# A change to a kernel

A Trainium2 kernel in raw Bass. Each change is traced through the code before it is run; then its result is given, and at the end why.

## The inputs

The reference program's inputs, by name, type and shape:

~~~text
x: float32 [64, 128, 256]
ctx_1024: float32 [64, 128, 256]
g_xattn: float32 [2]
g_ffn: float32 [2]
L0_xattn_W_qkv: float32 [256, 768]
L0_xattn_W_proj: float32 [256, 256]
L0_xattn_b_proj: float32 [256]
L0_ffn_router_w: float32 [8, 256]
L0_ffn_w1: float32 [8, 256, 1024]
L0_ffn_b1: float32 [8, 1024]
L0_ffn_w2: float32 [8, 1024, 256]
L0_ffn_b2: float32 [8, 256]
L1_xattn_wq: float32 [256, 256]
L1_xattn_wk: float32 [256, 256]
L1_xattn_wv: float32 [256, 256]
L1_xattn_wo: float32 [256, 256]
L1_ffn_gate_W: float32 [256, 4]
L1_ffn_gate_b: float32 [4]
L1_ffn_W1: float32 [4, 256, 256]
L1_ffn_b1: float32 [4, 256]
L1_ffn_g1: float32 [4, 256]
L1_ffn_be1: float32 [4, 256]
L1_ffn_W2: float32 [4, 256, 256]
L1_ffn_b2: float32 [4, 256]
L1_ffn_g2: float32 [4, 256]
L1_ffn_be2: float32 [4, 256]
~~~

## The kernel

This version passes the check below. Parts that the changes do not touch are left out, as marked.

~~~python
from contextlib import ExitStack
import concourse.bass as bass
from concourse import mybir
P = 128
ALU = mybir.AluOpType
ACT = mybir.ActivationFunctionType
AX_X = mybir.AxisListType.X
F32 = mybir.dt.float32
F32R = mybir.dt.float32r
BF16 = mybir.dt.bfloat16
I32 = mybir.dt.int32
U32 = mybir.dt.uint32
LN_EPS = 1e-5
class At:
    def __init__(self, pair, off, span=2):
        if isinstance(pair, int):
            pair, off = 0, span * pair + off
        self.pair, self.off, self.span = pair, off, span
    def __add__(self, n):
        return At(self.pair, self.off + n, self.span)
    def __sub__(self, n):
        return At(self.pair, self.off - n, self.span)
    @property
    def known(self):
        return isinstance(self.pair, int)
    @property
    def begun(self):
        return not self.known or self.off >= 0
    @property
    def at_edge(self):
        return self.known and self.off >= 0
    @property
    def parity(self):
        return self.off % 2
    def times(self, n, plus=0):
        return self.pair * (self.span * n) + (self.off * n + plus)
    def ring(self, count, n, plus=0):
        assert self.known or self.span % count == 0
        return self.pair * (self.span // count * n) + ((self.off // count) * n + plus)
    def within(self, count):
        return not self.known or 0 <= self.off < count
class Signal:
    def __init__(self, sem, per=1, base=0):
        self.sem, self.per, self.base = sem, per, base
    def after(self, batches):
        return Signal(self.sem, self.per, self.base + batches * self.per)
    def of(self, b):
        return self.sem
    def at(self, b, nth=None):
        return b.times(self.per, self.base + (self.per if nth is None else nth))
class Arrival:
    def __init__(self, sems, per=1, base=0):
        self.sems, self.per, self.base = sems, per, base
    def after(self, batches):
        return Arrival(self.sems, self.per, self.base + batches // len(self.sems) * 16 * self.per)
    def of(self, b):
        return self.sems[b.off % len(self.sems)]
    def at(self, b):
        return b.ring(len(self.sems), 16 * self.per, self.base + 16 * self.per)
# ... lines 60 to 73 left out
def flamingo_gated(nc, x, ctx_in, consts, gates, wq, wk, wv, wp, b_proj, router, w1_0, b1_0, w2_0, b2_0,
                   gate_w, gate_w_first, w1_1, w1_first_1, b2_1, g1_1, be1_1, w2_1, g2_1, be2_1, out):
    B, S, D = x.shape
    C = D // P
    H = 16
    DH = D // H
    N = B * S
    E0 = w1_0.shape[0]
    F0 = b1_0.shape[2] * P
    FC = F0 // P
    CAP = -(-3 * N // (2 * E0))
    G = 256
    GT = G // P
    BLOCKS = CAP // G
    NH = (N - E0) // G + E0
    OUT_BLOCKS = (E0 - 1) * BLOCKS + NH
    E1 = w1_1.shape[2]
    SOFT = float(DH) ** -0.5
    HP = 4
    FAR = float(1 << 20)
    assert S == P and C == 2 and DH == 16 and CAP % G == 0 and B % 8 == 0
    LEAD, TAIL, WARM, SPAN = 4, (13, 6), 16, 8
    CH = 4
    ATTENTION_WORDS = 18432
    QK_AT, PROB_AT = 7950, 12558
    PARTS = 4
    ZERO_PARTS = 12
    LAST_WEIGHTS, LAST_SPLIT = 2, 7
    F_AFTER = 67
    FIRST_WEIGHTS, FIRST_SPLIT, SPLIT_PARTS = 1, 5, 8
    assert E0 * CAP // P % ZERO_PARTS == 0
    es = ExitStack()
    with es:
        def sb(name, shape, dt=F32):
            return es.enter_context(nc.sbuf_tensor(name, shape, dt))
        def sem(name):
            return es.enter_context(nc.semaphore(name))
        def signal(name, per=1):
            return Signal(sem(name), per)
        def arrival(name, per=1, ring=2):
            return Arrival([sem(f"{name}_{n}") for n in range(ring)], per)
        x1_d = nc.dram_tensor("x1_d", (B, S, D), F32, kind="Internal").ap()
        x2_d = nc.dram_tensor("x2_d", (B, S, D), F32, kind="Internal").ap()
        x3_d = nc.dram_tensor("x3_d", (B, S, D), F32, kind="Internal").ap()
        slots_d = nc.dram_tensor("slots_d", (E0 * CAP, D), F32, kind="Internal").ap()
        eo_d = nc.dram_tensor("eo_d", (OUT_BLOCKS * G, D), F32, kind="Internal").ap()
        ps = es.enter_context(nc.psum_tensor("ps", [P, 8, 512], F32))
# ... lines 121 to 134 left out
        at = 288
# ... lines 136 to 163 left out
        def psb(name, shape, dt=F32):
            return phase.enter_context(nc.sbuf_tensor(name, shape, dt))
# ... lines 166 to 273 left out
        b2_hl = psb("b2_hl", [P, E1, D], F32R)
        ones2 = psb("ones2", [P, P], F32R)
# ... lines 276 to 278 left out
        be2_in = psb("be2_in", [P, D])
# ... lines 280 to 298 left out
        gw8_t = psb("gw8_t", [P, 2, P])
        h_st = psb("h_st", [P, E1, 6])
# ... lines 301 to 314 left out
        def signals(prefix, arrivals, counts):
            named = {name: arrival(prefix + name, per) for name, per in arrivals.items()}
            named.update({name: signal(prefix + name, per) for name, per in counts.items()})
            return named
# ... lines 319 to 329 left out
        y1 = {k: v if k in only_second else v.after(B) for k, v in attention.items()}
# ... lines 331 to 353 left out
        def pick(t, b):
            if b.known:
                return t[b.off]
            v = t[bass.ds(b.times(1), 1)]
            return v.rearrange("a p n -> p (a n)") if len(t.shape) == 3 else v.rearrange("a p t n -> p (a t) n")
        def token(t, b, n=1):
            return t[:, b.off:b.off + n] if b.known else t[:, bass.ds(b.times(1), n)]
        def chunk(b):
            assert b.off % CH == 0 and b.span % CH == 0
            return At(b.pair, b.off // CH, b.span // CH)
        def row(t, b):
            if b.known:
                return t[b.off]
            return t[bass.ds(b.times(1), 1)].rearrange("a p n -> p (a n)")
        block = es.enter_context(nc.Block())
        @block.sync
        def _(sp):
# ... lines 371 to 376 left out
            def expert_at(g):
                return sp.value_load(expert_of[0:1, g.off:g.off + 1], min_val=0, max_val=E0 - 1) if g.off else 0
            def block_at(g):
                return sp.value_load(block_of[0:1, g.off:g.off + 1], min_val=0, max_val=E0 * BLOCKS - 1) if g.off else 0
            def out_at(g):
                return sp.value_load(out_of[0:1, g.off:g.off + 1], min_val=0, max_val=OUT_BLOCKS - 1) if g.off else 0
            def weights(g):
                if (g - 2).begun:
                    sp.wait_ge(z["wh_done"].of(g - 2), z["wh_done"].at(g - 2))
                    sp.wait_ge(z["wl_done"].of(g - 2), z["wl_done"].at(g - 2))
                e = bass.ds(expert_at(g), 1)
                raw = w_raws[g.parity]
                sp.dma_start(raw[:, 0:C * F0], w1_0[e].rearrange("e p c f -> p (e c f)")).then_inc(z["w_came"].of(g), 16)
                sp.dma_start(raw[:, C * F0:2 * C * F0], w2_0[e].rearrange("e p c f -> p (e c f)")).then_inc(z["w_came"].of(g), 16)
                if (g - 3).begun:
                    sp.wait_ge(z["eo_done"].of(g - 3), z["eo_done"].at(g - 3))
                sp.dma_start(b1_in[:, g.off % 3, :], b1_0[e].rearrange("e p c -> p (e c)")).then_inc(z["w_came"].of(g), 16)
                sp.dma_start(b2_in[:, g.off % 3, :], b2_0[e].rearrange("e p c -> p (e c)")).then_inc(z["w_came"].of(g), 16)
            def layer1_weights():
                sp.wait_ge(s_padded, 3)
                for dst, src in ((w1f, w1_1), (w2f, w2_1), (gw_in, gate_w), (gw_first, gate_w_first), (w1_first, w1_first_1), (b2_raw, b2_1), (g1_in, g1_1),
                                 (be1_in, be1_1), (g2_in, g2_1), (be2_in, be2_1)):
                    sp.dma_start(dst[0:E1] if dst is be2_in else dst[:], src).then_inc(s_fw, 16)
            def attention_weights(n):
                for dst, src in ((w_q, wq), (w_k, wk), (w_vp, wv)):
                    sp.dma_start(dst[:], src[n]).then_inc(s_w[n], 16)
            def fstep(s):
                b = s + 4
                if b.within(B):
                    if (b - 8).begun:
                        sp.wait_ge(f["summed"].of(b - 8), f["summed"].at(b - 8))
                    if s.known and s.off < B + TAIL[1] - F_AFTER:
                        sp.wait_ge(y1["x1_stored"].of(b), y1["x1_stored"].at(b))
                    sp.dma_start(x3[:, b.off % 8, :], row(x3_d, b)).then_inc(f["x3_came"].of(b), 16)
                b = s - 4
                if b.within(B):
                    sp.wait_ge(f["mix"].of(b), f["mix"].at(b))
                    sp.dma_start(row(out, b), x4[:, b.parity, :]).then_inc(f["x4_stored"].of(b), 16)
            for n in range(2):
# ... lines 416 to 422 left out
                def step(s):
# ... lines 424 to 439 left out
                    if b.within(B):
                        sp.wait_ge(y["x1_done"].of(b), y["x1_done"].at(b))
                        sp.dma_start(row(dst_d, b), x1[:, b.off % 4, :]).then_inc(y["x1_stored"].of(b), 16)
                    if n == 0 and s.known and 0 <= s.off < ZERO_PARTS:
# ... lines 444 to 465 left out
                    def slots(g):
                        if (g - 3).begun:
                            sp.wait_ge(z["g_turned"].of(g - 3), z["g_turned"].at(g - 3))
                        sp.dma_start(xg[:, g.off % 3], slots_v[bass.ds(block_at(g), 1)].rearrange("g p t d -> p (g t) d"))\
                            .then_inc(z["xg_came"].of(g), 16)
# ... lines 471 to 491 left out
        def _(pool):
            def carrier():
                nc.gpsimd.tensor_tensor(pool_tick[:], neg_half[0:1], neg_half[0:1], ALU.mult)
# ... lines 495 to 499 left out
            def fstep(s):
                b = s - 2
                if b.within(B):
                    st = f["k_rstd"]
                    pool.wait_ge(f["k_stats"].of(b), f["k_stats"].at(b))
                    if (b - 1).begun:
                        pool.wait_ge(f["u_done"].of(b - 1), f["u_done"].at(b - 1))
                    nc.gpsimd.tensor_tensor(k_rs[:, 0, :], k_mv[:, :, 1], eps.to_broadcast([P, E1]), ALU.add).then_inc(st.sem, 1)
                    pool.wait_ge(st.of(b), st.at(b, 1))
                    nc.gpsimd.tensor_tensor(k_rs[:, 1, :], k_rs[:, 0, :], neg_half.to_broadcast([P, E1]), ALU.pow).then_inc(st.sem, 1)
                    pool.wait_ge(f["gwt_done"].of(b), f["gwt_done"].at(b))
                    pool.wait_ge(st.of(b), st.at(b, 2))
                    nc.gpsimd.tensor_tensor(k_rw[:], k_rs[:, 1, :], gw8[:, b.parity, 0:E1], ALU.mult).then_inc(st.sem, 1)
                b = s + 1
                if b.within(B):
                    st = f["rstd"]
                    pool.wait_ge(f["st"].of(b), f["st"].at(b))
                    if (b - 1).begun:
                        pool.wait_ge(f["xf_done"].of(b - 1), f["xf_done"].at(b - 1))
                    nc.gpsimd.tensor_tensor(frs[:, 0:1], fmv[:, 1:2], eps, ALU.add).then_inc(st.sem, 1)
                    pool.wait_ge(st.of(b), st.at(b, 1))
                    nc.gpsimd.tensor_tensor(frs[:, 1:2], frs[:, 0:1], neg_half, ALU.pow).then_inc(st.sem, 1)
                    pool.wait_ge(st.of(b), st.at(b, 2))
                    nc.gpsimd.tensor_tensor(frs[:, 2:3], fmv[:, 0:1], frs[:, 1:2], ALU.mult).then_inc(st.sem, 1)
                    pool.wait_ge(st.of(b), st.at(b, 3))
                    nc.gpsimd.tensor_tensor(frs[:, 3:4], frs[:, 2:3], neg_one, ALU.mult).then_inc(st.sem, 1)
                b = s - 1
                if b.within(B):
                    pool.wait_ge(f["gate_mix"].of(b), f["gate_mix"].at(b))
                    if (b - 2).begun:
                        pool.wait_ge(f["gw_turned"].of(b - 2), f["gw_turned"].at(b - 2))
                    nc.gpsimd.tensor_tensor(gw8[:, b.parity, 0:E1], gwa[:], gwb[:], ALU.add).then_inc(f["gwt_done"].sem, 1)
                b = s - 2
                if b.within(B):
                    pool.wait_ge(f["u_done"].of(b), f["u_done"].at(b))
                    if (b - 1).begun:
                        pool.wait_ge(f["summed"].of(b - 1), f["summed"].at(b - 1))
                    nc.gpsimd.tensor_tensor(u2s[:], u2g[:, 0:2, :], u2g[:, 2:4, :], ALU.add).then_inc(f["halved"].sem, 1)
                b = s
                if b.within(B):
                    st = f["h_rstd"]
                    pool.wait_ge(f["h_stats"].of(b), f["h_stats"].at(b))
                    if (b - 1).begun:
                        pool.wait_ge(f["z_act"].of(b - 1), f["z_act"].at(b - 1))
                    nc.gpsimd.tensor_tensor(h_rs[:, 0, :], h_mv[:, :, 1], eps.to_broadcast([P, E1]), ALU.add).then_inc(st.sem, 1)
                    pool.wait_ge(st.of(b), st.at(b, 1))
                    nc.gpsimd.tensor_tensor(h_rs[:, 1, :], h_rs[:, 0, :], neg_half.to_broadcast([P, E1]), ALU.pow).then_inc(st.sem, 1)
                b = s - 2
                if b.within(B):
                    pool.wait_ge(f["halved"].of(b), f["halved"].at(b))
                    nc.gpsimd.tensor_tensor(u2t[:], u2s[:, 0, :], u2s[:, 1, :], ALU.add).then_inc(f["summed"].sem, 1)
                    pool.wait_ge(f["summed"].of(b), f["summed"].at(b, 1))
                    nc.gpsimd.tensor_tensor(rest[:, b.parity, :], u2t[:], x3[:, b.off % 8, :], ALU.add).then_inc(f["summed"].sem, 1)
                b = s - 3
                if b.within(B):
                    pool.wait_ge(f["summed"].of(b), f["summed"].at(b))
                    pool.wait_ge(f["mixed_done"].of(b), f["mixed_done"].at(b))
                    if (b - 2).begun:
                        pool.wait_ge(f["x4_stored"].of(b - 2), f["x4_stored"].at(b - 2))
                    nc.gpsimd.tensor_tensor(x4[:, b.parity, :], rest[:, b.parity, :], mixed[:, b.parity, :], ALU.add).then_inc(f["mix"].sem, 1)
            for n in range(2):
                y = sy[n]
                def masked(dst, src):
                    return nc.gpsimd.tensor_tensor(dst, src.unsqueeze(2).to_broadcast([P, 2, 2, P]),
                                                   head_mask.unsqueeze(1).unsqueeze(3).to_broadcast([P, 2, 2, P]), ALU.mult)
                def rstd(stats, mv, rs, steps, b):
                    pool.wait_ge(stats.of(b), stats.at(b))
                    if (b - 1).begun:
                        pool.wait_ge(steps.of(b - 1), steps.at(b - 1))
                    nc.gpsimd.tensor_tensor(rs[:, 0:1], mv[:, 1:2], eps, ALU.add).then_inc(steps.sem, 1)
                    pool.wait_ge(steps.of(b), steps.at(b, 1))
                    nc.gpsimd.tensor_tensor(rs[:, 1:2], rs[:, 0:1], neg_half, ALU.pow).then_inc(steps.sem, 1)
                def step(s):
                    b = s + 1
                    if b.within(B):
                        if (b - 1).begun:
                            pool.wait_ge(y["xh_done"].of(b - 1), y["xh_done"].at(b - 1))
                        rstd(y["n1_stats"], mv1, rs1, y["n1_rstd"], b)
                    b = s - 5
                    if n == 0 and b.within(B):
                        if (b - 1).begun:
                            pool.wait_ge(y["xh2_done"].of(b - 1), y["xh2_done"].at(b - 1))
                        rstd(y["n2_stats"], mv2, rs2, y["n2_rstd"], b)
                    b = s + 3
                    if n == 1 and b.within(B):
                        if (b - 4).begun:
                            pool.wait_ge(y["x2_done"].of(b - 4), y["x2_done"].at(b - 4))
                        nc.gpsimd.tensor_copy(slot_in[:, b.off % 4, :], token(slot_all, b)).then_inc(y["slot_read"].sem, 1)
                        pool.wait_ge(y["slot_read"].of(b), y["slot_read"].at(b))
                        if not b.known:
                            carrier()
                        pool.indirect_dma_start(
                            out=y_in[:, b.off % 4, :], out_offset=None, in_=eo_d[0:E0 * CAP, :],
                            in_offset=bass.IndirectOffsetOnAxis(ap=slot_in[:, b.off % 4, 0:1], axis=0),
                            bounds_check=E0 * CAP - 1, oob_is_err=False).then_inc(y["y_came"].of(b), 16)
                    b = s - 1
                    if n == 0 and b.within(B):
                        pool.wait_ge(y["xh_done"].of(b), y["xh_done"].at(b))
                        if b.known and b.off == 0:
                            pool.wait_ge(s_bias, 1)
                        nc.gpsimd.tensor_tensor(x_in[:, b.off % 8, :], x_in[:, b.off % 8, :], bp_g[:], ALU.add)\
                            .then_inc(y["res_biased"].sem, 1)
                    b = s - 4
                    if b.within(B):
                        pool.wait_ge(y["o_t_done"].of(b), y["o_t_done"].at(b))
# ... lines 605 to 625 left out
                    if n == 0 and b.within(B):
# ... lines 627 to 632 left out
                        pool.indirect_dma_start(
                            out=slots_d, out_offset=bass.IndirectOffsetOnAxis(ap=slot_s[:, chunk(b - j).parity, j:j + 1], axis=0),
                            in_=xh2[:, b.off % 8, :], in_offset=None,
                            bounds_check=E0 * CAP - 1, oob_is_err=False).then_inc(y["scattered"].of(b), 16)
                    if n == 1 and s.known and s.off >= F_AFTER - 4:
                        fstep(At(0, s.off - F_AFTER))
# ... lines 639 to 646 left out
        def _(act):
# ... lines 648 to 652 left out
            def fstep(s):
                b = s + 1
                if b.within(B):
                    act.wait_ge(f["rstd"].of(b), f["rstd"].at(b))
                    if (b - 8).begun:
                        act.wait_ge(f["mixed_done"].of(b - 8), f["mixed_done"].at(b - 8))
                    nc.scalar.activation(xf[:, b.off % 8, 0:D], x3[:, b.off % 8, :], ACT.Identity, scale=frs[:, 1:2], bias=frs[:, 3:4])\
                        .then_inc(f["xf_done"].sem, 1)
                    act.wait_ge(f["x_turned"].of(b), f["x_turned"].at(b))
                    if (b - 2).begun:
                        act.wait_ge(f["gates_done"].of(b - 2), f["gates_done"].at(b - 2))
                    nc.scalar.activation(xft_hi[:, b.parity].rearrange("p c k -> p (c k)"), ps[:, 0, 0:D], ACT.Copy)\
                        .then_inc(f["x_hi_done"].sem, 1)
                b = s
                if b.within(B):
                    act.wait_ge(f["h_rstd"].of(b), f["h_rstd"].at(b))
                    if (b - 2).begun:
                        act.wait_ge(f["z_turned"].of(b - 2), f["z_turned"].at(b - 2))
                    for e in range(E1):
                        nc.scalar.activation(z1[:, b.parity, e, :], ps[:, 2 + e // 2, (e % 2) * D:(e % 2 + 1) * D], ACT.Copy,
                                             scale=h_rs[:, 1, e:e + 1]).then_inc(f["z_act"].sem, 1)
                    act.wait_ge(f["gate_steps"].of(b), f["gate_steps"].at(b))
                    if (b - 1).begun:
                        act.wait_ge(f["gate_mix"].of(b - 1), f["gate_mix"].at(b - 1))
                    nc.scalar.activation(gexp[:], gdiff[:], ACT.Exp).then_inc(f["gexp_done"].sem, 1)
                b = s - 2
                if b.within(B):
                    act.wait_ge(f["gw_turned"].of(b), f["gw_turned"].at(b))
                    if (b - 2).begun:
                        act.wait_ge(f["be_done"].of(b - 2), f["be_done"].at(b - 2))
                    nc.scalar.activation(gw8_t[0:E1, b.parity, :], ps[0:E1, 1, 0:P], ACT.Copy).then_inc(f["gw_t_done"].sem, 1)
                b = s
                if b.within(B):
                    if (b - 2).begun:
                        act.wait_ge(f["down1_done"].of(b - 2), f["down1_done"].at(b - 2))
                    for e in range(E1):
                        if e % 2 == 0:
                            act.wait_ge(f["z_turned"].of(b), f["z_turned"].at(b, e // 2 + 1))
                        for c in range(C):
                            nc.scalar.activation(a_t[:, b.parity, e, c, :], ps[:, 4 + e // 2, (e % 2 * 2 + c) * P:(e % 2 * 2 + c + 1) * P],
                                                 ACT.Relu, scale=g1_in[:, e, c:c + 1], bias=be1_in[:, e, c:c + 1])\
                                .then_inc(f["a_done"].sem, 1)
            for n in range(2):
# ... lines 696 to 698 left out
                def step(s):
# ... lines 700 to 767 left out
                    if n == 0 and s.known and FIRST_SPLIT <= s.off < FIRST_SPLIT + SPLIT_PARTS:
# ... lines 769 to 771 left out
                        nc.scalar.activation(w_hl[:, 0, 0, cols], w_raw0[:, cols], ACT.Copy)\
                            .then_inc(s_first_hi if k < SPLIT_PARTS - 1 else z["wh_done"].sem, 1 if k < SPLIT_PARTS - 1 else PARTS)
                    if n == 1 and s.off == LAST_SPLIT:
                        act.wait_ge(s_fw, 16 * 10)
                        nc.scalar.activation(be2_in[0:E1], be2_in[0:E1], ACT.Copy, scale=g_t[0:E1, 3:4]).then_inc(s_fset, 1)
                    if n == 1 and s.off == LAST_SPLIT + 12:
                        act.wait_ge(s_fset2, 8)
# ... lines 779 to 797 left out
                if n == 0:
                    def split_weights(g):
                        act.wait_ge(z["w_came"].of(g), z["w_came"].at(g))
                        if (g - 2).begun:
                            act.wait_ge(z["down_done"].of(g - 2), z["down_done"].at(g - 2))
                        for k in range(PARTS):
                            cols = slice(k * 4096 // PARTS, (k + 1) * 4096 // PARTS)
                            nc.scalar.activation(w_hl[:, g.parity, 0, cols], w_raws[g.parity][:, cols], ACT.Copy).then_inc(z["wh_done"].sem, 1)
                    def turned(g):
                        for c in range(C):
                            act.wait_ge(z["g_turned"].of(g), z["g_turned"].at(g, c + 1))
                            if c == 0:
                                if (g - 2).begun:
                                    act.wait_ge(z["up_done"].of(g - 2), z["up_done"].at(g - 2))
                            nc.scalar.activation(xgt_hi[:, g.parity, c, :], ps[:, 6 + c, 0:G], ACT.Copy)\
                                .then_inc(z["xg_hi_done"].sem, 1)
                    act.wait_ge(sy[0]["slots_steps"].of(last_chunk), sy[0]["slots_steps"].at(last_chunk))
                    turned(At(0, 0))
                    for n_g in range(NH):
# ... lines 817 to 819 left out
                        for fc in range(FC):
                            act.wait_ge(z["up_done"].of(g), z["up_done"].at(g, fc + 1))
                            if fc >= 4:
                                act.wait_ge(z["hid_lo_done"].of(g), z["hid_lo_done"].at(g, fc - 3))
                            elif (g - 1).begun:
                                act.wait_ge(z["hid_lo_done"].of(g - 1), z["hid_lo_done"].at(g - 1, FC - 3 + fc))
                            nc.scalar.activation(hid[:, fc % 4, :], ps[:, 2 + fc % 4, 0:G], ACT.Gelu,
                                                 bias=b1_in[:, g.off % 3, fc:fc + 1]).then_inc(z["hid_done"].sem, 1)
                            if fc % 2 == 1:
                                if fc == 1 and (g - 1).begun:
                                    act.wait_ge(z["down_done"].of(g - 1), z["down_done"].at(g - 1))
                                act.wait_ge(z["hid_done"].of(g), z["hid_done"].at(g, fc + 1))
                                nc.scalar.activation(hid_hi[:, fc, :], hid[:, fc % 4, :], ACT.Copy).then_inc(z["hid_hi_made"].sem, 1)
                        if (g + 1).within(NH):
                            turned(g + 1)
                            split_weights(g + 1)
            run_steps(act, B, 4, 4, 11, fstep, SPAN, start=B + TAIL[1] - F_AFTER)
        @block.tensor
        def _(pe):
            pe.wait_ge(s_cst, 48)
            pe.wait_ge(s_cst2, 4)
            pe.wait_ge(s_set, 3)
            def fstep(s):
                b = s
                if b.within(B):
                    pe.wait_ge(f["x_lo_done"].of(b), f["x_lo_done"].at(b))
                    if (b - 1).begun:
                        pe.wait_ge(f["z_act"].of(b - 1), f["z_act"].at(b - 1))
                    for half in range(2):
                        dst = ps[:, 2 + half, :]
                        two = slice(2 * half, 2 * half + 2)
                        for c in range(C):
                            for xt, w in ((xft_hi, w1_hi), (xft_hi, w1_lo), (xft_lo, w1_hi)):
                                mm = pe.matmul(dst, xt[:, b.parity, c, :], w[:, c, two, :].rearrange("p e n -> p (e n)"),
                                               start=(c == 0 and w is w1_hi and xt is xft_hi), stop=(c == C - 1 and xt is xft_lo))
                        mm.then_inc(f["up1_done"].sem, 1)
                b = s - 3
                if b.within(B):
                    pe.wait_ge(f["gw_t_done"].of(b), f["gw_t_done"].at(b))
                    if (b - 1).begun:
                        pe.wait_ge(f["mixed_done"].of(b - 1), f["mixed_done"].at(b - 1))
                    if (b + 2).within(B):
                        pe.wait_ge(f["gates_read"].of(b + 2), f["gates_read"].at(b + 2))
                    pe.matmul(ps[:, 1, 256:512], gw8_t[:, b.parity, :], be2_in[:], start=True, stop=True).then_inc(f["be_done"].sem, 1)
                b = s
                if b.within(B):
                    if (b - 1).begun:
                        pe.wait_ge(f["gates_read"].of(b - 1), f["gates_read"].at(b - 1))
                    if (b - 3).begun:
                        pe.wait_ge(f["gw_t_done"].of(b - 3), f["gw_t_done"].at(b - 3))
                    if (b - 4).begun:
                        pe.wait_ge(f["mixed_done"].of(b - 4), f["mixed_done"].at(b - 4))
                    for c in range(C):
                        pe.matmul(ps[:, 1, 128:128 + 2 * E1], xft_hi[:, b.parity, c, :], gw_hl[:, c].rearrange("p h e -> p (h e)"),
                                  start=(c == 0), stop=False, skip_group_check=True)
                        mm = pe.matmul(ps[:, 1, 128:128 + E1], xft_lo[:, b.parity, c, :], gw_hl[:, c, 0, :],
                                       start=False, stop=(c == C - 1), skip_group_check=True)
                    mm.then_inc(f["gates_done"].sem, 1)
                b = s + 1
                if b.within(B):
                    pe.wait_ge(f["xf_done"].of(b), f["xf_done"].at(b))
                    if (b - 1).begun:
                        pe.wait_ge(f["x_lo_done"].of(b - 1), f["x_lo_done"].at(b - 1))
                    for c in range(C):
                        mm = pe.transpose(ps[:, 0, c * P:(c + 1) * P], xf[:, b.off % 8, c * P + 1:(c + 1) * P + 1], ident)
                    mm.then_inc(f["x_turned"].sem, 1)
                b = s - 1
                if b.within(B):
                    if (b - 1).begun:
                        pe.wait_ge(f["u_done"].of(b - 1), f["u_done"].at(b - 1))
                    else:
                        pe.wait_ge(y1["x1_done"].of(At(0, B - 1)), y1["x1_done"].at(At(0, B - 1)))
                    for e in range(E1):
                        if e % 2 == 0:
                            pe.wait_ge(f["a_done"].of(b), f["a_done"].at(b, 4 * (e // 2) + 4))
                        dst = ps[:, 6 + e // 2, (e % 2) * D:(e % 2 + 1) * D]
                        if e % 2 == 0:
                            pe.matmul(ps[:, 6 + e // 2, :], ones2[:], b2_hl[:, e:e + 2, :].rearrange("p e n -> p (e n)"),
                                      start=True, stop=False, skip_group_check=True)
                        for c in range(C):
                            mm = pe.matmul(dst, a_t[:, b.parity, e, c, :], w2f[:, e, c, :], start=False, stop=True, skip_group_check=True)
                        if e % 2 == 1:
                            mm.then_inc(f["down1_done"].sem, 1)
                b = s - 2
                if b.within(B):
                    pe.wait_ge(f["k_rstd"].of(b), f["k_rstd"].at(b))
                    if (b + 2).within(B):
                        pe.wait_ge(f["gates_read"].of(b + 2), f["gates_read"].at(b + 2))
                    if (b - 1).begun:
                        pe.wait_ge(f["mixed_done"].of(b - 1), f["mixed_done"].at(b - 1))
                    pe.transpose(ps[0:E1, 1, 0:P], gw8[:, b.parity, :], ident).then_inc(f["gw_turned"].sem, 1)
                b = s
                if b.within(B):
                    if (b - 1).begun:
                        pe.wait_ge(f["a_done"].of(b - 1), f["a_done"].at(b - 1))
                    for e in range(E1):
                        if e % 2 == 0:
                            pe.wait_ge(f["z_act"].of(b), f["z_act"].at(b, e + 2))
                        for c in range(C):
                            mm = pe.transpose(ps[:, 4 + e // 2, (e % 2 * 2 + c) * P:(e % 2 * 2 + c + 1) * P],
                                              z1[:, b.parity, e, c * P:(c + 1) * P], ident)
                        if e % 2 == 1:
                            mm.then_inc(f["z_turned"].sem, 1)
            for n in range(2):
# ... lines 924 to 926 left out
                def scores_turned(b):
                    p = b.parity
                    for j in range(HP):
                        r0 = 32 * j
                        pe.matmul(scores[:, j, :], ones_r[r0:r0 + 32, :], nmax_x[r0:r0 + 32, p].rearrange("p a k -> p (a k)"),
                                  start=True, stop=False, skip_group_check=True)
                    pe.wait_ge(y["qm_done"].of(b), y["qm_done"].at(b))
                    for hf in range(2):
                        for j in range(HP):
                            r0 = 32 * j
                            mm = pe.matmul(scores[:, j, hf * 256:(hf + 1) * 256], qk[r0:r0 + 32, b.off % 4, 2 + hf, :],
                                           qm[r0:r0 + 32, p, hf, :, :].rearrange("p m k -> p (m k)"),
                                           start=False, stop=True, skip_group_check=True)
                    mm.then_inc(y["s2_done"].sem, 1)
                def max_scores(b):
# ... lines 942 to 955 left out
                def step(s):
# ... lines 957 to 967 left out
                    if b.within(B):
# ... lines 969 to 971 left out
                        if (b - 2).begun:
                            pe.wait_ge(y["x1_done"].of(b - 2), y["x1_done"].at(b - 2))
                        elif (b - 1).begun:
                            pe.wait_ge(y["o_pad_done"].of(b - 1), y["o_pad_done"].at(b - 1))
# ... lines 976 to 989 left out
                    def projections(w, part, src):
                        for m in range(C):
                            for c in range(C):
                                mm = pe.matmul(b5[:, (part + m) * P:(part + m + 1) * P], w[:, c, m * P:(m + 1) * P],
                                               src[:, c, :], start=(c == 0), stop=(c == C - 1))
                        return mm
# ... lines 996 to 1025 left out
                    if n == 0:
                        counts = (s - 10).off % CH == 0 and (s - 10).within(B)
                        routes = (s - 6).within(B)
                        if (counts or routes) and not (s - 3).within(B):
                            if (s - 5).within(B):
                                pe.wait_ge(y["x1_done"].of(s - 5), y["x1_done"].at(s - 5))
                            else:
                                pe.wait_ge(y["lg_read"].of(s - 7), y["lg_read"].at(s - 7))
# ... lines 1034 to 1059 left out
                    if b.within(B):
                        pe.wait_ge(y["o_lo_done"].of(b), y["o_lo_done"].at(b))
                        if not (b + 1).within(B):
                            pe.wait_ge(y["x1_done"].of(b - 1), y["x1_done"].at(b - 1))
                        if b.known and b.off == 0:
                            pe.wait_ge(s_wp[n], 3)
# ... lines 1066 to 1089 left out
                if n == 0:
                    pe.wait_ge(sy[0]["slots_steps"].of(last_chunk), sy[0]["slots_steps"].at(last_chunk))
                    def turn(g):
                        pe.wait_ge(z["xg_came"].of(g), z["xg_came"].at(g))
                        if (g - 1).begun:
                            pe.wait_ge(z["xg_lo_done"].of(g - 1), z["xg_lo_done"].at(g - 1))
                        for c in range(C):
                            for t in range(GT):
                                mm = pe.transpose(ps[:, 6 + c, t * P:(t + 1) * P], xg[:, g.off % 3, t, c * P:(c + 1) * P], ident)
                            mm.then_inc(z["g_turned"].sem, 1)
                    turn(At(0, 0))
                    for n_g in range(NH):
# ... lines 1102 to 1121 left out
                        for fc in range(FC):
                            pe.wait_ge(z["hid_lo_done"].of(g), z["hid_lo_done"].at(g, fc + 1))
                            at = C * F0 + fc * D
                            for i in range(GT):
# ... lines 1126 to 1128 left out
                                for ht, w in ((hid_hi, 0), (hid_hi, 1), (hid_lo, 0)):
                                    mm = pe.matmul(ps[:, q, i * D:(i + 1) * D], ht[:, fc, i * P:(i + 1) * P], w_hl[:, q, w, at:at + D],
                                                   start=(fc == 0 and i == 0 and k == 0), stop=(fc == FC - 1 and k == 2), skip_group_check=True)
                                    k += 1
                        mm.then_inc(z["down_done"].sem, 1)
            run_steps(pe, B, 4, 4, 11, fstep, SPAN, start=B + TAIL[1] - F_AFTER)
        @block.vector
        def _(dve):
            def carrier():
                dve.memset(dve_tick[:], 0.0)
# ... lines 1139 to 1146 left out
            dve.wait_ge(s_tanh, 1)
            def stats(banks, st, sig, done, b, half):
                dve.wait_ge(done.of(b), done.at(b, half + 1))
                for e in (2 * half, 2 * half + 1):
                    nc.vector.bn_stats(st[:, e, :], ps[:, banks + half, (e % 2) * D:(e % 2 + 1) * D]).then_inc(sig.sem, 1)
            def stats_in_all(st, mv, sig, b):
                dve.wait_ge(sig.of(b), sig.at(b, E1))
                if not b.known:
                    carrier()
                for e in range(E1):
                    nc.vector.bn_aggr(mv[:, e, :], st[:, e, :]).then_inc(sig.sem, 1)
            def fstep(s):
                b = s - 1
                if b.within(B):
                    gm = f["gate_mix"]
                    dve.wait_ge(f["gexp_done"].of(b), f["gexp_done"].at(b))
                    if (b - 1).begun:
                        dve.wait_ge(f["gwt_done"].of(b - 1), f["gwt_done"].at(b - 1))
                    nc.vector.tensor_scalar(gsum[:], gexp[:], 1.0, None, ALU.add).then_inc(gm.sem, 1)
                    dve.wait_ge(gm.of(b), gm.at(b, 1))
                    nc.vector.reciprocal(gw[:, 0:1], gsum[:]).then_inc(gm.sem, 1)
                    dve.wait_ge(gm.of(b), gm.at(b, 2))
                    nc.vector.tensor_scalar(gw[:, 1:2], gexp[:], gw[:, 0:1], None, ALU.mult).then_inc(gm.sem, 1)
                    nc.vector.tensor_scalar(gwa[:], iota_e[:, 0:E1], gidx[:, 0:1], gw[:, 0:1], ALU.is_equal, ALU.mult).then_inc(gm.sem, 1)
                    dve.wait_ge(gm.of(b), gm.at(b, 3))
                    nc.vector.tensor_scalar(gwb[:], iota_e[:, 0:E1], gidx[:, 1:2], gw[:, 1:2], ALU.is_equal, ALU.mult).then_inc(gm.sem, 1)
                b = s - 2
                if b.within(B):
                    dve.wait_ge(f["k_rstd"].of(b), f["k_rstd"].at(b))
                    if (b - 1).begun:
                        dve.wait_ge(f["halved"].of(b - 1), f["halved"].at(b - 1))
                    for e in range(E1):
                        nc.vector.scalar_tensor_tensor(out=u2g[:, e, :], in0=ps[:, 6 + e // 2, (e % 2) * D:(e % 2 + 1) * D],
                                                       scalar=k_rw[:, e:e + 1], in1=g2_in[:, e, :],
                                                       op0=ALU.mult, op1=ALU.mult).then_inc(f["u_done"].sem, 1)
                b = s
                if b.within(B):
                    stats(2, h_st, f["h_stats"], f["up1_done"], b, 0)
                    stats(2, h_st, f["h_stats"], f["up1_done"], b, 1)
                    stats_in_all(h_st, h_mv, f["h_stats"], b)
                    dve.wait_ge(f["gates_done"].of(b), f["gates_done"].at(b))
                    nc.vector.tensor_copy(gpart[:], ps[:, 1, 128 + E1:128 + 2 * E1]).then_inc(f["gates_half"].sem, 1)
                    dve.wait_ge(f["gates_half"].of(b), f["gates_half"].at(b))
                    nc.vector.tensor_tensor(gpad[:, b.parity, 0:E1], ps[:, 1, 128:128 + E1], gpart[:], ALU.add).then_inc(f["gates_read"].sem, 1)
                b = s - 3
                if b.within(B):
                    dve.wait_ge(f["be_done"].of(b), f["be_done"].at(b))
                    if (b - 2).begun:
                        dve.wait_ge(f["mix"].of(b - 2), f["mix"].at(b - 2))
                    nc.vector.scalar_tensor_tensor(out=mixed[:, b.parity, :], in0=xf[:, b.off % 8, 0:D], scalar=g_t[:, 3:4],
                                                   in1=ps[:, 1, 256:512], op0=ALU.mult, op1=ALU.add).then_inc(f["mixed_done"].sem, 1)
                b = s
                if b.within(B):
                    gs = f["gate_steps"]
                    dve.wait_ge(f["gates_read"].of(b), f["gates_read"].at(b))
                    if not b.known:
                        carrier()
                    nc.vector.max(gtop[:], gpad[:, b.parity, :]).then_inc(gs.sem, 1)
                    dve.wait_ge(gs.of(b), gs.at(b, 1))
                    if not b.known:
                        carrier()
                    nc.vector.max_index(gtopi[:], gtop[:], gpad[:, b.parity, :]).then_inc(gs.sem, 1)
# ... lines 1209 to 1214 left out
                if b.within(B):
                    dve.wait_ge(f["x_hi_done"].of(b), f["x_hi_done"].at(b))
                    nc.vector.tensor_tensor(xft_lo[:, b.parity].rearrange("p c k -> p (c k)"), ps[:, 0, 0:D],
                                            xft_hi[:, b.parity].rearrange("p c k -> p (c k)"), ALU.subtract).then_inc(f["x_lo_done"].sem, 1)
                b = s - 1
                if b.within(B):
                    stats(6, k_st, f["k_stats"], f["down1_done"], b, 0)
                b = s + 2
                if b.within(B):
# ... lines 1224 to 1235 left out
            for n in range(2):
# ... lines 1237 to 1239 left out
                def step(s):
                    b = s - 1
                    if b.within(B):
# ... lines 1243 to 1245 left out
                        nc.vector.tensor_reduce(nmax[:, b.parity, :, 0:4], scores.rearrange("p a (r k) -> p a r k", k=P),
                                                AX_X, ALU.max, negate=True).then_inc(y["max_done"].sem, 1)
                    b = s + 1
                    if b.within(B):
# ... lines 1250 to 1338 left out
                    if b.within(B):
# ... lines 1340 to 1344 left out
                        res = x_in if n == 0 else x2
                        nc.vector.tensor_tensor(x1[:, b.off % 4, :], b6[:, 0:D], res[:, b.off % 8, :], ALU.add).then_inc(y["x1_done"].sem, 1)
                    b = s + 3
                    if n == 1 and b.within(B):
# ... lines 1349 to 1353 left out
                    if n == 0 and b.within(B):
                        dve.wait_ge(y["x1_done"].of(b), y["x1_done"].at(b))
                        nc.vector.bn_stats(st2[:], x1[:, b.off % 4, :]).then_inc(y["n2_stats"].sem, 1)
                        dve.wait_ge(y["n2_stats"].of(b), y["n2_stats"].at(b, 1))
# ... lines 1358 to 1402 left out
                    if n == 1 and s.off == LAST_SPLIT + 5:
                        dve.wait_ge(s_fset2, 4)
                        nc.vector.tensor_scalar(w1_mean[:], w1_mean[:], 1.0 / D, None, ALU.mult).then_inc(s_fset2, 1)
                        nc.vector.tensor_tensor(gw_in[:], gw_in[:], gw_first[:], ALU.subtract).then_inc(s_fset2, 1)
                        nc.vector.tensor_scalar(ones2[0:2], ident[0:2, :], 0.0, 1.0, ALU.mult, ALU.add).then_inc(s_fset2, 1)
                    if n == 1 and s.off == LAST_SPLIT + 8:
                        dve.wait_ge(s_fset2, 5)
# ... lines 1410 to 1451 left out
                    if n == 1 and s.off == LAST_SPLIT + 35:
                        nc.vector.memset(gw8_t[:], 0.0).then_inc(s_fset2, 1)
                        dve.wait_ge(s_fset2, 23)
                        nc.vector.scalar_tensor_tensor(out=b2_hl[0:2].rearrange("p e n -> p (e n)"),
# ... lines 1456 to 1466 left out
                if n == 0:
# ... lines 1468 to 1489 left out
                    def split_weights(g):
                        if (g - 2).begun:
                            dve.wait_ge(z["down_done"].of(g - 2), z["down_done"].at(g - 2))
                        for k in range(PARTS):
                            cols = slice(k * 4096 // PARTS, (k + 1) * 4096 // PARTS)
                            dve.wait_ge(z["wh_done"].of(g), z["wh_done"].at(g, k + 1))
                            nc.vector.tensor_tensor(w_hl[:, g.parity, 1, cols], w_raws[g.parity][:, cols], w_hl[:, g.parity, 0, cols],
                                                    ALU.subtract).then_inc(z["wl_done"].sem, 1)
                    def turned(g):
                        for c in range(C):
                            dve.wait_ge(z["xg_hi_done"].of(g), z["xg_hi_done"].at(g, c + 1))
                            if c == 0:
                                if (g - 2).begun:
                                    dve.wait_ge(z["up_done"].of(g - 2), z["up_done"].at(g - 2))
                            nc.vector.tensor_tensor(xgt_lo[:, g.parity, c, :], ps[:, 6 + c, 0:G], xgt_hi[:, g.parity, c, :],
                                                    ALU.subtract).then_inc(z["xg_lo_done"].sem, 1)
                    turned(At(0, 0))
                    for n_g in range(NH):
# ... lines 1508 to 1525 left out
                        for i in range(GT):
                            nc.vector.tensor_tensor(eo[:, g.parity, i, :], ps[:, g.parity, i * D:(i + 1) * D], b2_in[:, g.off % 3, :], ALU.add)\
                                .then_inc(z["eo_done"].sem, 1)
                    nc.vector.memset(b2_hl[:].bitcast(F32), 0.0).then_inc(s_padded, 1)
                    nc.vector.memset(ones2[:].bitcast(F32), 0.0).then_inc(s_padded, 1)
                    nc.vector.memset(be2_in[:], 0.0).then_inc(s_padded, 1)
                    dve.wait_ge(s_padded, 3)
            run_steps(dve, B, 4, 4, 11, fstep, None, start=B + TAIL[1] - F_AFTER)
# ... lines 1534 to 1555 left out
def _lay_out(i):
    import numpy as np
    B = i["x"].shape[0]
    a = {k: np.asarray(v) for k, v in i.items()}
    def rows(w):
        return w.reshape(-1, 128, w.shape[-1]).transpose(1, 0, 2)
    def by_score_order(w):
        return w.reshape(2, 4, 2, 16, -1).transpose(1, 0, 2, 3, 4).reshape(w.shape)
    def rows_then(w, last):
        return np.concatenate([w[1:], last[None, :]])
    def first_rows(w):
        return np.concatenate([np.broadcast_to(w[0:1], (255, w.shape[1])), np.zeros((1, w.shape[1]), w.dtype)])
# ... lines 1568 to 1594 left out
def kernel(**inputs):
# ... lines 1596 to 1601 left out
    for name, a in _lay_out(inputs).items():
        arrays[f"in_{name}_dram"] = a
        args[name] = nc.dram_tensor(f"in_{name}_dram", a.shape, _mybir.dt.from_np(a.dtype), kind="ExternalInput").ap()
    shape = _np.asarray(inputs["x"]).shape
    out = nc.dram_tensor("out_0_dram", shape, _mybir.dt.float32, kind="ExternalOutput").ap()
# ... lines 1607 to 1610 left out
~~~

## The check

Each version is built for the chip and then run in the instruction-level simulator with its race detector on. The run must end, and the outputs must be finite and agree with the reference within bounds. A version can fail by a data race, a semaphore race, a deadlock, NaN or inf, wrong values, a read of memory that it has not written, or a refusal by the build. The simulator fills memory that was never written with NaN and refuses most reads of bytes that still belong to an earlier tile.

## Change 1, to the kernel above

~~~diff
--- before.py
+++ after.py
@@ -580,7 +580,7 @@
                         if (b - 1).begun:
                             pool.wait_ge(y["xh2_done"].of(b - 1), y["xh2_done"].at(b - 1))
                         rstd(y["n2_stats"], mv2, rs2, y["n2_rstd"], b)
-                    b = s + 3
+                    b = s + 4
                     if n == 1 and b.within(B):
                         if (b - 4).begun:
                             pool.wait_ge(y["x2_done"].of(b - 4), y["x2_done"].at(b - 4))
@@ -840,6 +840,14 @@
             pe.wait_ge(s_cst2, 4)
             pe.wait_ge(s_set, 3)
             def fstep(s):
+                b = s - 3
+                if b.within(B):
+                    pe.wait_ge(f["gw_t_done"].of(b), f["gw_t_done"].at(b))
+                    if (b - 1).begun:
+                        pe.wait_ge(f["mixed_done"].of(b - 1), f["mixed_done"].at(b - 1))
+                    if (b + 2).within(B):
+                        pe.wait_ge(f["gates_read"].of(b + 2), f["gates_read"].at(b + 2))
+                    pe.matmul(ps[:, 1, 256:512], gw8_t[:, b.parity, :], be2_in[:], start=True, stop=True).then_inc(f["be_done"].sem, 1)
                 b = s
                 if b.within(B):
                     pe.wait_ge(f["x_lo_done"].of(b), f["x_lo_done"].at(b))
@@ -853,14 +861,6 @@
                                 mm = pe.matmul(dst, xt[:, b.parity, c, :], w[:, c, two, :].rearrange("p e n -> p (e n)"),
                                                start=(c == 0 and w is w1_hi and xt is xft_hi), stop=(c == C - 1 and xt is xft_lo))
                         mm.then_inc(f["up1_done"].sem, 1)
-                b = s - 3
-                if b.within(B):
-                    pe.wait_ge(f["gw_t_done"].of(b), f["gw_t_done"].at(b))
-                    if (b - 1).begun:
-                        pe.wait_ge(f["mixed_done"].of(b - 1), f["mixed_done"].at(b - 1))
-                    if (b + 2).within(B):
-                        pe.wait_ge(f["gates_read"].of(b + 2), f["gates_read"].at(b + 2))
-                    pe.matmul(ps[:, 1, 256:512], gw8_t[:, b.parity, :], be2_in[:], start=True, stop=True).then_inc(f["be_done"].sem, 1)
                 b = s
                 if b.within(B):
                     if (b - 1).begun:
@@ -875,6 +875,15 @@
                         mm = pe.matmul(ps[:, 1, 128:128 + E1], xft_lo[:, b.parity, c, :], gw_hl[:, c, 0, :],
                                        start=False, stop=(c == C - 1), skip_group_check=True)
                     mm.then_inc(f["gates_done"].sem, 1)
+                b = s - 1
+                if b.within(B):
+                    if not (b - 1).begun:
+                        pe.wait_ge(y1["x1_done"].of(At(0, B - 1)), y1["x1_done"].at(At(0, B - 1)))
+                    for e in (0, 2):
+                        if (b - 1).begun:
+                            pe.wait_ge(f["u_done"].of(b - 1), f["u_done"].at(b - 1, e + 2))
+                        pe.matmul(ps[:, 6 + e // 2, :], ones2[:], b2_hl[:, e:e + 2, :].rearrange("p e n -> p (e n)"),
+                                  start=True, stop=False, skip_group_check=True)
                 b = s + 1
                 if b.within(B):
                     pe.wait_ge(f["xf_done"].of(b), f["xf_done"].at(b))
@@ -885,17 +894,10 @@
                     mm.then_inc(f["x_turned"].sem, 1)
                 b = s - 1
                 if b.within(B):
-                    if (b - 1).begun:
-                        pe.wait_ge(f["u_done"].of(b - 1), f["u_done"].at(b - 1))
-                    else:
-                        pe.wait_ge(y1["x1_done"].of(At(0, B - 1)), y1["x1_done"].at(At(0, B - 1)))
                     for e in range(E1):
                         if e % 2 == 0:
                             pe.wait_ge(f["a_done"].of(b), f["a_done"].at(b, 4 * (e // 2) + 4))
                         dst = ps[:, 6 + e // 2, (e % 2) * D:(e % 2 + 1) * D]
-                        if e % 2 == 0:
-                            pe.matmul(ps[:, 6 + e // 2, :], ones2[:], b2_hl[:, e:e + 2, :].rearrange("p e n -> p (e n)"),
-                                      start=True, stop=False, skip_group_check=True)
                         for c in range(C):
                             mm = pe.matmul(dst, a_t[:, b.parity, e, c, :], w2f[:, e, c, :], start=False, stop=True, skip_group_check=True)
                         if e % 2 == 1:
@@ -1170,6 +1172,9 @@
                     nc.vector.tensor_scalar(gwa[:], iota_e[:, 0:E1], gidx[:, 0:1], gw[:, 0:1], ALU.is_equal, ALU.mult).then_inc(gm.sem, 1)
                     dve.wait_ge(gm.of(b), gm.at(b, 3))
                     nc.vector.tensor_scalar(gwb[:], iota_e[:, 0:E1], gidx[:, 1:2], gw[:, 1:2], ALU.is_equal, ALU.mult).then_inc(gm.sem, 1)
+                b = s
+                if b.within(B):
+                    stats(2, h_st, f["h_stats"], f["up1_done"], b, 0)
                 b = s - 2
                 if b.within(B):
                     dve.wait_ge(f["k_rstd"].of(b), f["k_rstd"].at(b))
@@ -1181,7 +1186,6 @@
                                                        op0=ALU.mult, op1=ALU.mult).then_inc(f["u_done"].sem, 1)
                 b = s
                 if b.within(B):
-                    stats(2, h_st, f["h_stats"], f["up1_done"], b, 0)
                     stats(2, h_st, f["h_stats"], f["up1_done"], b, 1)
                     stats_in_all(h_st, h_mv, f["h_stats"], b)
                     dve.wait_ge(f["gates_done"].of(b), f["gates_done"].at(b))
~~~

### Trace

1. The hunks in diff order:
   - Pool `step`: gather offset `b = s + 3` becomes `b = s + 4` (`slot_in`, `y_in`, rings of 4; `y_came`).
   - PE `fstep`: the `be_done` matmul of s-3 (bank 1, columns 256:512) moves ahead of `up1` (banks 2, 3).
   - PE: the bias matmuls of s-1 (`ones2`, `b2_hl`, banks 6, 7) move ahead of the x transposes (bank 0). Their wait on `u_done` is split into counts 2 and 4.
   - PE: the old waits and bias matmuls leave the down loop.
   - DVE: `stats(2, ..., b, 0)` of s moves ahead of the `u2g` block of s-2.

2. Gather, slots. At pool step 10 the new b is 14, slot 2, and the wait is `x2_done` of 10. DVE makes x2 at `b = s + 3`, so x2 of 10 belongs to DVE step 7. It consumes gather 10, issued at pool step 6. Slot 2 of `y_in` and `slot_in` is therefore free, and no cycle forms. The first trip is s = -4 with b = 0. `LEAD` is 4, and `fstep` already starts at s.off - F_AFTER = -4 for its own `s + 4`. `run_steps` is left out, so the exact range is not visible. `token` and `y_in[:, b.off % 4, :]` accept the larger offset.

3. Gather, semaphore. Can gathers 12 and 14 be in flight together on one semaphore? The Trainium skill's DMA page says that two DMAs in flight on one semaphore can fill each other's count. The `x2_done` wait proves only gather 10. Earlier in pool step 10, `rstd(y["n1_stats"], ...)` waits for `n1_stats` of 11. In the old code b was 13, and the statistics of x2 of 11 directly implied that gather 11 had landed. x2 of 12 is made in DVE step 9. If the statistics of 11 follow it on the DVE queue, `n1_stats` of 11 also proves that gather 12 landed. Pool needs these statistics at the start of step 10, which suits production in DVE step 9. The DVE lines that make `n1_stats` are left out, so their place relative to x2 is unseen. The question stays open, with no unordered pair shown by printed lines.

4. `be` matmul, bank 1. At s = 10 it writes for b = 7. It waits for `gw_t_done` of 7 (ACT's read of the turned gates), `mixed_done` of 6 (DVE's last read of columns 256:512) and `gates_read` of 9 (DVE's gate read). All the bank's earlier readers are covered. The next PE write there is gates of 10, as before. Does DVE read `mixed` of 7 while gates of 10 write? In DVE order `gates_done` of 10 is waited for first, before `mixed` of 7, so the bank is quiet. The gw transpose of 8 then waits for `mixed_done` of 7 and `gates_read` of 10. The start flag clears bits before the gate group opens, so no partial sum is lost.

5. Does the earlier `be` create a cycle? Its three waits are met by ACT step 9 and DVE step 9. Those need `be_done` of 6, `gates_done` of 9 and `gw_turned` of 7, all from PE step 9. At s = 3, b = 0 and the `mixed_done` wait is absent; `gates_read` of 2 comes from DVE step 2. At s = B + 2, b + 2 = B + 1 is out of range and that wait drops. No cycle is found.

6. Bias matmuls, steady trip s = 10, b = 9. Bank 6 is written after `u_done` of 8 at 2, when the reads of e = 0, 1 are over. Bank 7 is written after 4, when e = 2, 3 are over. `k_stats` of 8 read these banks before `k_rstd` of 8, which the `u2g` block awaits, so those reads are ordered too. While PE writes bank 6, DVE reads bank 7: different banks, which the Trainium skill's PSUM page allows. One engine issues all four increments, and the skill describes VectorE's queue as strict FIFO.

7. Bits in banks 6 and 7: the only PE work now between bias and down is the x transpose into bank 0. A starting write clears only its own bank, so the bias bits stay set and the later `start=False` matmuls add. Each bank's second expert uses the other 256 columns, covered by the 512-wide bias.

8. The DVE order and PE's earlier wait are tested together. PE 10 now waits for `u_done` of 8 before `x_turned` of 11. DVE step 10 first does gate_mix of 9, then stats half 0 of 10, which needs `up1_done` of 10; PE issued that earlier in the same step. Next, `u2g` of 8 needs `k_rstd` of 8, first in pool step 10, which depends on `k_stats` of 8 and `gwt_done` of 8 from the previous steps. `halved` of 7 is pool step 9. None needs `x_turned` of 11. In turn `up1` of 10 needs `x_lo_done` of 10 and `z_act` of 9, not `u_done` of 8. No cycle forms. For s = B the stats block drops out, while bias of B-1 still waits for `u_done` of B-2.

9. First bias, s = 1, b = 0: the wait on `x1_done` of B-1 now precedes the transpose of x 2. Could x1 of B-1 sit behind `x_lo` of 2 on DVE? `k_stats` of 0 follows that block in DVE's `fstep(1)` and needs down 0, which already came after this wait. A DVE order with x1 behind `fstep(1)` would have hung the passing version. ACT's `fstep(1)` likewise ends needing `z_turned` of 1, after the old wait. The earlier wait adds no new dependency that matters.

10. Operands of the early bias: `ones2` and `b2_hl` are written by DVE around LAST_SPLIT + 5 and + 35. PE has already waited for `x_lo_done` of 1, later on DVE's queue than both. The removed `a_done` wait does not guard them, and it remains on the down matmuls for `a_t`.

11. Moved h statistics: writing `h_st[:, 0:2]` for 10 must follow `bn_aggr` of 9. Gate_mix of 9 waits for `gexp_done` of 9, which ACT issues after `h_rstd` of 9, which pool makes after `h_stats` of 9 is full. The overwrite is ordered. Counts per batch remain 2 + 2 + 4 = 8, and the aggregate's wait at 4 still needs both halves. Bank 2 is released by `up1_done` count 1 while PE fills bank 3.

12. Weighing: the PE and DVE moves close on printed waits. The riskiest new access is the gather of s+4, and the place of the `n1_stats` producer is unseen. A semaphore race is the main alternative. No certain fault appears, so the forecast leans to a pass.

Verdict before the run: it passes the check (chance of passing: 64 in 100).

### Result

The version passed the check. It also gave the right result on a Trainium2 chip.

## Why change 1 passed

A near version failed with a data race:

~~~text
PsumBankConflict: PSUM bank conflict (core 0): DVE READ(ps) and the earlier PE WRITE(ps) both use PSUM bank 1, partitions 0-31, and nothing orders them: the earlier instruction is PE instruction #12676 and engine DVE is only synchronized with PE instructions through #12673.
Prior Instruction I-30688 :  PE Matmult wait:S[f_gates_read]>=3 out=[dt.float32@ps_set+768:[[4096, 128], [1, 256]]] in=[dt.float32@be2_in_set:[[256, 128], [1, 256]], dt.float32@gw8_t_set:[[256, 128], [1, 128]]] start_tensor_calc=True stop_tensor_calc=True tile_size=(128, 128) tile_position=(0, 0)  update:S[f_be_done]++1
[cut]
~~~

From that version to this one:

~~~diff
--- before.py
+++ after.py
@@ -841,4 +841,12 @@
             pe.wait_ge(s_set, 3)
             def fstep(s):
+                b = s - 3
+                if b.within(B):
+                    pe.wait_ge(f["gw_t_done"].of(b), f["gw_t_done"].at(b))
+                    if (b - 1).begun:
+                        pe.wait_ge(f["mixed_done"].of(b - 1), f["mixed_done"].at(b - 1))
+                    if (b + 2).within(B):
+                        pe.wait_ge(f["gates_read"].of(b + 2), f["gates_read"].at(b + 2))
+                    pe.matmul(ps[:, 1, 256:512], gw8_t[:, b.parity, :], be2_in[:], start=True, stop=True).then_inc(f["be_done"].sem, 1)
                 b = s
                 if b.within(B):
@@ -877,12 +885,4 @@
                         pe.matmul(ps[:, 6 + e // 2, :], ones2[:], b2_hl[:, e:e + 2, :].rearrange("p e n -> p (e n)"),
                                   start=True, stop=False, skip_group_check=True)
-                b = s - 3
-                if b.within(B):
-                    pe.wait_ge(f["gw_t_done"].of(b), f["gw_t_done"].at(b))
-                    if (b - 1).begun:
-                        pe.wait_ge(f["mixed_done"].of(b - 1), f["mixed_done"].at(b - 1))
-                    if (b + 2).within(B):
-                        pe.wait_ge(f["gates_read"].of(b + 2), f["gates_read"].at(b + 2))
-                    pe.matmul(ps[:, 1, 256:512], gw8_t[:, b.parity, :], be2_in[:], start=True, stop=True).then_inc(f["be_done"].sem, 1)
                 b = s + 1
                 if b.within(B):
~~~

The easiest break is PSUM bank 1. PE's `be_done` matmul writes columns 256:512; DVE's `gpart` and `gpad` lines read columns from 128 of the same bank.

At s = 3 the matmul is for b = 0 and waits for `gates_read` of 2, count 3. That covers DVE's gate reads up to batch 2, not batch 3. Batch 3 is ordered only by PE's queue: the matmul now stands first in `fstep`, before the gate matmuls, whose last one increments `gates_done`. DVE waits for `gates_done` of 3 before reading. The Trainium skill's TensorE page states that matmuls complete in program order, so that count also means the earlier `be_done` write is over.

The near version issued the same block after the gate group and the two bias matmuls. `gates_done` of 3 could then release DVE while the `be_done` matmul still wrote. The message fits: it shows `S[f_gates_read]>=3`, `ps_set+768` (bank 1, column 256) and DVE ordered only through #12673. That is likely the last gate matmul: two bias matmuls and then #12676 follow it. The DVE read is likely `gpart` or `gpad`.

The deciding rule, from the message and the PSUM page, is that two engines need an order per bank and quadrant, even at disjoint columns.

The trace in hindsight. The forecast was right. Step 4 decided it, though it closes the point only in part. It names `gates_read` of 9 and "The next PE write there is gates of 10", but never says that DVE's gate read of 10 is ordered after the `be_done` write because `gates_done` of 10 comes later on PE. Step 12 ranks the gather as the riskiest access, while the near run failed at bank 1. Step 3 rested on the unseen `n1_stats` producer, but `y_came` has a ring of 4, so gathers 12 and 14 do not share a semaphore; the run reported no semaphore race there. Step 2's place for x2 and its range of s, and step 9's place for `x_lo`, also rested on left-out lines.

To carry over. When a PE matmul moves within a step and shares a PSUM bank with a group that another engine reads, check whether it stays ahead of the matmul whose increment releases that reader, because a wait on the previous batch's read does not cover the current one.
